# A change to a kernel

A Trainium2 kernel in raw Bass. Each change is traced through the code before it is run; then its result is given, and at the end why.

## The inputs

The reference program's inputs, by name, type and shape:

~~~text
x: float32 [128, 64, 384]
adj: int32 [128, 64, 64]
L0_gnn_W1: float32 [384, 384]
L0_gnn_b1: float32 [384]
L0_gnn_W2: float32 [384, 384]
L0_gnn_b2: float32 [384]
L0_gnn_W3: float32 [384, 384]
L0_gnn_b3: float32 [384]
L0_gnn_W4: float32 [384, 384]
L0_gnn_b4: float32 [384]
L0_ffn_g1: float32 [384]
L0_ffn_b1: float32 [384]
L0_ffn_g2: float32 [384]
L0_ffn_b2: float32 [384]
L0_ffn_Wr: float32 [384]
L0_ffn_br: float32 []
L0_ffn_Wq: float32 [384, 384]
L0_ffn_bq: float32 [384]
L0_ffn_Wk: float32 [384, 384]
L0_ffn_bk: float32 [384]
L0_ffn_Wv: float32 [384, 384]
L0_ffn_bv: float32 [384]
L0_ffn_Wo: float32 [384, 384]
L0_ffn_bo: float32 [384]
L0_ffn_Wm: float32 [384, 384]
L0_ffn_bm: float32 [384]
L0_ffn_W1: float32 [384, 1536]
L0_ffn_bf1: float32 [1536]
L0_ffn_W2: float32 [1536, 384]
L0_ffn_bf2: float32 [384]
~~~

## The kernel

This version passes the check below. Parts that the changes do not touch are left out, as marked.

~~~python
from contextlib import ExitStack
import numpy as np
import concourse.bass as bass
from concourse import mybir
F32 = mybir.dt.float32
F32R = mybir.dt.float32r
I32 = mybir.dt.int32
ALU = mybir.AluOpType
ACT = mybir.ActivationFunctionType
AX = mybir.AxisListType
P = 128
B, L, D = 128, 64, 384
C = D // P
H, DH, F = 12, 32, 1536
HC = P // DH
FC = F // P
T = 4
GT = T * P
GB = GT // L
G = B * L // GT
K = max(1, int(round(0.15 * L)))
# ... lines 22 to 34 left out
    earlier = (m[None, :] < p[:, None] % L) * 1.0
# ... lines 36 to 40 left out
def program(nc, x, adj, gW1, gb1, gW2, gb2, gW3, gb3, gW4, gb4, g1, b1, g2, b2, Wr, br, Wq, bq, Wk, bk,
# ... lines 42 to 52 left out
    with ExitStack() as ctx:
# ... lines 54 to 57 left out
        bank = [ctx.enter_context(nc.psum_tensor(f"bank{i}", [P, 512], F32)) for i in range(8)]
# ... lines 59 to 62 left out
        earlier = cst[:, 2 * P + L:2 * P + 2 * L]
# ... lines 64 to 78 left out
        g_bias = p1("g_bias", [P, D])
# ... lines 80 to 82 left out
        mhalf = p1("mhalf", [P, T])
        eps = p1("eps", [P, T])
        with ExitStack() as stage:
# ... lines 86 to 106 left out
            with nc.Block() as block:
# ... lines 108 to 117 left out
                def _(sp):
                    for dst, src in loads:
                        sp.dma_start(dst, src, allow_slow_non_contiguous=True).then_inc(loaded, 16)
                @block.vector
                def _(dve):
# ... lines 123 to 130 left out
                    for c in range(C):
# ... lines 132 to 138 left out
                        nc.vector.tensor_tensor(fold["wm"][:, c, D:D + 1], raw["wr"][:, c:c + 1], col["g1"][:, c:c + 1],
                                                ALU.mult).then_inc(made, 1)
# ... lines 141 to 157 left out
                    nc.vector.tensor_tensor(bqT[:, :], v[:, 16:16 + C], col["bq"][:, :], ALU.add).then_inc(low, 1)
# ... lines 159 to 162 left out
                    for c in range(C):
                        ins = nc.vector.tensor_scalar(bv_rows[:, c, :], picked, bvT[:, c:c + 1], None, ALU.mult)
                    ins.then_inc(placed, 1)
# ... lines 166 to 222 left out
        x_in = p1("x_in", [P, T, D])
        xn = p1("xn", [P, T, D])
        adj_in = p1("adj_in", [P, T, L], I32)
        XT = [p1(f"xt{i}", [P, C, GT], F32R) for i in range(2)]
        TT = [p1(f"tt{i}", [P, C, GT], F32R) for i in range(2)]
# ... lines 228 to 233 left out
        g_sb = p1("g_sb", [P, T, D])
        xg = p1("xg", [P, T, D])
# ... lines 236 to 238 left out
        NHT = [p1(f"nht{i}", [P, C, GT], F32R) for i in range(2)]
# ... lines 240 to 243 left out
        p_blk = p1("p_blk", [P, C, T, 2, HC * K])
        prob = kT[0:H * K, 0:GB * L].rearrange("p (b m) -> p b m", b=GB)
        scatT = kT[0:RR, GT:2 * GT].rearrange("p (t n) -> p t n", t=T)
        r_sb = kT[0:RR, 2 * GT:2 * GT + D]
        ctxT = p1("ctxT", [P, C, GB * K])
# ... lines 249 to 261 left out
        mvh = p1("mvh", [P, T, 2])
# ... lines 263 to 265 left out
        with ExitStack() as c1:
            q = {n: sem(n, c1) for n in (
                "x_loaded adj_loaded x1_stored h_stored zeroed zeroed_pool "
                "var_ready rstd_ready xn_ready xg_ready adj_read rn_ready xt_mm xt_hi xt_lo t_mm t_hi t_lo att_mm "
                "logits_ready exp_done product_ready exp2_done blocks_ready fn_mm fn_taken y_mm y_hi y_lo g_mm g_taken g_added "
# ... lines 271 to 277 stand in the diff
            NORM_STEPS, GNN_STEPS, ATTN_STEPS, POOL_STEPS = 7, 18, 15, 4
            def parts(i):
                return (slice(0, L), slice(L, P))[i]
            def over_groups(eng, both):
                both(0, None, 1)
# ... lines 283 to 287 left out
            with nc.Block() as block:
                @block.sync
                def _(sp):
                    def load(g):
                        sp.wait_ge(q["xn_ready"], g * T)
                        sp.wait_ge(q["xg_ready"], g)
                        sp.dma_start(x_in[:, :, :], x_g[g]).then_inc(q["x_loaded"], 16)
                        sp.wait_ge(q["adj_read"], g)
                        sp.dma_start(adj_in[:, :, :], adj_g[g]).then_inc(q["adj_loaded"], 16)
                    def both(a, b, nxt):
                        if nxt is not None:
                            load(nxt)
                        if b is not None:
                            sp.wait_ge(q["h_ready"], b * T + T)
                            sp.dma_start(h_g[b], y_sb[:, :, 0:D]).then_inc(q["h_stored"], 16)
                        if a is not None:
                            sp.wait_ge(q["x1_taken"], a * T + T)
                            sp.dma_start(x1_g[a], x1[:, :, :]).then_inc(q["x1_stored"], 16)
                    sp.dma_start(x_in[:, :, :], x_g[0]).then_inc(q["x_loaded"], 16)
# ... lines 307 to 311 left out
                def _(pool):
                    nc.gpsimd.memset(Fb[:, :, :], 0.0)
                    nc.gpsimd.memset(Nb[:, :, :], 0.0)
                    nc.gpsimd.memset(scat[:, :, :], 0.0)
                    nc.gpsimd.memset(gath[:, :, :], 0.0)
                    nc.gpsimd.memset(q_blk[:, :, :, :, :], 0.0)
                    nc.gpsimd.memset(p_blk[:, :, :, :, :], 0.0).then_inc(q["zeroed_pool"], 1)
# ... lines 319 to 349 stand in the diff
                def _(act):
                    def xt_hi(g):
                        for c in range(C):
                            act.wait_ge(q["xt_mm"], g * 3 + c + 1)
                            nc.scalar.copy(XT[0][:, c, :], bank[c][:, :]).then_inc(q["xt_hi"], 1)
                    def t_hi(g):
                        for c in range(C):
                            act.wait_ge(q["t_mm"], g * 3 + c + 1)
                            nc.scalar.activation(TT[0][:, c, :], bank[(3, 0, 1)[c]][:, :], ACT.Identity,
# ... lines 359 to 368 left out
                    def fn_take(g):
                        for n, (dst, b) in enumerate(((FT, 3), (NT, 0))):
                            act.wait_ge(q["fn_mm"], g * 2 + n + 1)
                            nc.scalar.copy(dst[:, :, :], bank[b][:, :]).then_inc(q["fn_taken"], 1)
                    def y_hi(g):
                        for c in range(C):
                            act.wait_ge(q["y_mm"], g * 3 + c + 1)
                            nc.scalar.copy(XT[0][:, c, :], bank[1 + c][:, :]).then_inc(q["y_hi"], 1)
                    def g_take(g, ts):
                        for t in ts:
                            act.wait_ge(q["g_mm"], g * T + t + 1)
                            nc.scalar.copy(g_sb[:, t, :], bank[t][:, 0:D]).then_inc(q["g_taken"], 1)
                    def ng_hi(g, cs):
                        for c in cs:
                            act.wait_ge(q["ng_mm"], g * 3 + c + 1)
                            nc.scalar.copy(TT[0][:, c, :], bank[c][:, :]).then_inc(q["ng_hi"], 1)
                    def nht_hi(g):
                        for c in range(C):
                            act.wait_ge(q["nht_mm"], g * 3 + c + 1)
                            nc.scalar.copy(NHT[0][:, c, :], bank[4 + c][:, :]).then_inc(q["nht_hi"], 1)
                    def wm_take(g, ts):
                        act.wait_ge(q["h_stored"], g * 16)
                        for t in ts:
                            act.wait_ge(q["wm_mm"], g * T + t + 1)
                            nc.scalar.copy(y_sb[:, t, :], bank[(7, 4, 5, 6)[t]][:, 0:WM]).then_inc(q["wm_taken"], 1)
# ... lines 394 to 396 left out
                    def k_take(g, cs):
                        for c in cs:
                            act.wait_ge(q["k_mm"], g * 3 + c + 1)
                            nc.scalar.activation(kT[:, c * GT:(c + 1) * GT], bank[(7, 4, 5)[c]][:, :], ACT.Identity,
                                                 bias=bkT[:, c:c + 1]).then_inc(q["k_taken"], 1)
# ... lines 402 to 409 left out
                    def exp_logits(g):
                        act.wait_ge(q["lg_taken"], g + 1)
                        nc.scalar.activation(prob, prob, ACT.Exp).then_inc(q["lgexp"], 1)
                    def pt_take(g):
                        act.wait_ge(q["pt_mm"], g + 1)
                        pt = bank[6][:, 0:T * H * K].rearrange("p (t c k) -> p c t k", t=T, c=C)
                        for i in range(2):
                            nc.scalar.copy(p_blk[parts(i), :, :, i, :], pt[parts(i), :, :, :]).then_inc(q["pt_taken"], 1)
                    def st_take(g):
# ... lines 419 to 425 stand in the diff
                                r = slice(h * DH, (h + 1) * DH)
                                dst = ctxT[r, :, n * 4 * K:(n + 1) * 4 * K].rearrange("p c (b k) -> p c b k", b=4)
                                ins = nc.scalar.copy(dst, pv[r, :, :, h, :])
                            ins.then_inc(q["pv_taken"], 1)
# ... lines 430 to 449 stand in the diff
                            k_take(b, (1, 2))
                        if a is not None:
                            fn_take(a)
                        if b is not None:
# ... lines 454 to 475 stand in the diff
                    dve.wait_ge(q["zeroed_pool"], 1)
                    nc.vector.memset(POOL[0][:, :, :].bitcast(F32), 0.0).then_inc(q["zeroed"], 1)
                    nc.vector.memset(POOL[1][:, :, :].bitcast(F32), 0.0).then_inc(q["zeroed"], 1)
                    dve.wait_ge(q["zeroed"], 2)
                    count = {}
                    def stepper(name, g, per, first):
                        if first:
                            count[name] = 0
                        def step(ins):
                            count[name] += 1
                            ins.then_inc(q[name], 1)
                            dve.wait_ge(q[name], g * per + count[name])
                        return step
                    def wide(a):
                        return a.unsqueeze(2).to_broadcast([a.shape[0], T, L])
                    def stat(src, into, step):
                        for t in range(T):
                            ins = nc.vector.bn_stats(stats[:, t, :], src[:, t, 0:D])
                        step(ins)
                        nc.vector.tensor_copy(order[:, :], stats[:, 0, 0:1])
# ... lines 496 to 511 stand in the diff
                                                                scalar=0.0, op0=ALU.mult, op1=ALU.add,
                                                                accum_out=small[:, 11, t:t + 1]))
                        step(nc.vector.tensor_scalar(sm(12), sm(11), beta[:, 0:1], None, ALU.add))
                        assert count["norm_step"] == NORM_STEPS, count
                    def masks(g):
                        step = stepper("gnn_step", g, GNN_STEPS, True)
# ... lines 518 to 520 left out
                        nc.vector.tensor_scalar(neg[:, 0, :, :], adj_in[:, :, :], 0, NEG, ALU.is_equal, ALU.mult)
                        step(nc.vector.tensor_scalar(neg[:, 1, :, :], adj_in[:, :, :], 1, NEG, ALU.is_equal, ALU.mult))
                        nc.vector.scalar_tensor_tensor(out=prior[:, :, :], in0=adj_in[:, :, :], scalar=6.0, in1=neg[:, 0, :, :],
                                                       op0=ALU.mult, op1=ALU.add).then_inc(q["adj_read"], 1)
# ... lines 525 to 528 left out
                    def lows(mm_bank, part, hi_sem, lo_sem, g, cs=range(C)):
                        for c in cs:
                            dve.wait_ge(q[hi_sem], g * 3 + c + 1)
                            nc.vector.tensor_tensor(part[1][:, c, :], bank[mm_bank + c][:, :], part[0][:, c, :], ALU.subtract)\
                                .then_inc(q[lo_sem], 1)
                    def t_lo(g):
                        for c in range(C):
                            dve.wait_ge(q["t_hi"], g * 3 + c + 1)
                            nc.vector.scalar_tensor_tensor(out=TT[1][:, c, :], in0=bank[(3, 0, 1)[c]][:, :], scalar=cT[:, c:c + 1],
                                                           in1=TT[0][:, c, :], op0=ALU.add, op1=ALU.subtract)\
                                .then_inc(q["t_lo"], 1)
                    def att_logits(g):
# ... lines 541 to 543 left out
                        for i in range(2):
                            r = parts(i)
                            ins = nc.vector.tensor_tensor(att_v[r, :, :], att[r, :, i * L:(i + 1) * L], wide(sm(12)[r]), ALU.add)
                        step(ins)
                        for i in range(2):
                            ins = nc.vector.scalar_tensor_tensor(out=lg[:, i, :, :], in0=att_v, scalar=1.0 / 28.0,
# ... lines 550 to 554 left out
                        nc.vector.tensor_tensor(lgf, lgf, small8[:, 0, :].unsqueeze(2).to_broadcast([P, 8, L]), ALU.subtract)\
                            .then_inc(q["logits_ready"], 1)
                    def att_product(g):
                        step = stepper("gnn_step", g, GNN_STEPS, False)
                        lgf = lg[:, :, :, :].rearrange("p a t m -> p (a t) m")
                        dve.wait_ge(q["exp_done"], g * 2 + 2)
                        nc.vector.tensor_reduce(sm(13), prior[:, :, :], AX.X, ALU.add)
                        step(nc.vector.tensor_reduce(small8[:, 1, :], lgf, AX.X, ALU.add))
                        step(nc.vector.tensor_tensor(sm(16), sm(13), small8[:, 1, 0:4], ALU.mult))
                        nc.vector.reciprocal(sm(17), small8[:, 1, 4:8])
                        step(nc.vector.reciprocal(sm(16), sm(16)))
                        step(nc.vector.tensor_tensor(prior[:, :, :], prior[:, :, :], lg[:, 0, :, :], ALU.mult))
                        step(nc.vector.tensor_tensor(prior[:, :, :], prior[:, :, :], wide(sm(16)), ALU.mult))
                        step(nc.vector.tensor_tensor(prior[:, :, :], prior[:, :, :], keep[:, 0, :, :], ALU.mult))
                        step(nc.vector.tensor_tensor(prior[:, :, :], prior[:, :, :], neg[:, 0, :, :], ALU.add))
# ... lines 570 to 572 left out
                        for i in range(2):
                            r = parts(i)
                            nc.vector.tensor_tensor(Nb[r, :, i * L:(i + 1) * L], lg[r, 1, :, :], wide(sm(17)[r]), ALU.mult)
                    def att_blocks(g):
                        step = stepper("gnn_step", g, GNN_STEPS, False)
                        dve.wait_ge(q["exp2_done"], g + 1)
                        step(nc.vector.tensor_reduce(sm(18), prior[:, :, :], AX.X, ALU.add))
                        step(nc.vector.reciprocal(sm(18), sm(18)))
                        for i in range(2):
# ... lines 582 to 595 stand in the diff
                        assert count["gnn_step"] == GNN_STEPS, count
                    def normalise_twice(g):
                        dve.wait_ge(q["rstd1_ready"], g + 1)
                        for t in range(T):
                            nc.vector.tensor_scalar(hid[:, t, :], x1[:, t, :], mvh[:, t, 0:1], small[:, 3, t:t + 1],
                                                    ALU.subtract, ALU.mult).then_inc(q["hid_ready"], 1)
                        for t in range(T):
                            dve.wait_ge(q["hid_ready"], g * T + t + 1)
                            nc.vector.tensor_scalar(nh[:, t, :], hid[:, t, :], small[:, 5, t:t + 1], None, ALU.mult)\
                                .then_inc(q["nh_ready"], 1)
                    def scores(g):
                        step = stepper("attn_step", g, ATTN_STEPS, True)
                        dve.wait_ge(q["z_exp"], g + 1)
                        step(nc.vector.tensor_scalar(sm(9), sm(8), 1.0, None, ALU.add))
                        step(nc.vector.reciprocal(sm(9), sm(9)))
                        nc.vector.tensor_tensor(diag, node.unsqueeze(1).to_broadcast([P, T, L]), wide(sm(9)), ALU.mult)\
                            .then_inc(q["score_diag"], 1)
                    def picks(g):
                        step = stepper("attn_step", g, ATTN_STEPS, False)
# ... lines 615 to 617 left out
                        nc.vector.tensor_reduce(sm(20), bc[:, :, :], AX.X, ALU.add)
                        step(nc.vector.tensor_tensor(cmp[:, 0, :, :], bc[:, :, :], node.unsqueeze(1).to_broadcast([P, T, L]), ALU.mult))
                        step(nc.vector.tensor_reduce(sm(9), cmp[:, 0, :, :], AX.X, ALU.add))
# ... lines 621 to 634 left out
                        for i in range(2):
# ... lines 636 to 641 left out
                            for t in range(T):
                                ins = nc.vector.tensor_scalar(scat[r, t, (2 * t + i) * K:(2 * t + i + 1) * K], iota[r],
                                                              small[r, 21, t:t + 1], None, ALU.is_equal)
                        ins.then_inc(q["picks_ready"], 1)
                        assert count["attn_step"] == ATTN_STEPS - 4, count
                    def unrouted(g):
                        dve.wait_ge(q["picks_ready"], g + 1)
                        for t in range(T):
                            nc.vector.scalar_tensor_tensor(out=y_sb[:, t, 0:D], in0=y_sb[:, t, 0:D], scalar=small[:, 22, t:t + 1],
                                                           in1=hid[:, t, :], op0=ALU.mult, op1=ALU.add).then_inc(q["y_ready"], 1)
# ... lines 652 to 659 left out
                    def queries(g):
                        dve.wait_ge(q["q_mm"], g + 1)
                        qp = bank[4][:, 0:C * GB * K].rearrange("p (c b k) -> p c b k", c=C, b=GB)
                        for h in range(HC):
                            r = slice(h * DH, (h + 1) * DH)
                            for c in range(C):
                                ins = nc.vector.tensor_scalar(q_blk[r, c, :, c * HC + h, :], qp[r, c, :, :], bqT[r, c:c + 1], None,
                                                              ALU.add)
                        ins.then_inc(q["q_taken"], 1)
                    mx = small8[0:H * K, 2, :]
                    def logits(g):
                        step = stepper("attn_step", g, ATTN_STEPS, False)
                        dve.wait_ge(q["lg_mm"], g + 1)
                        lgp = bank[5][0:H * K, :].rearrange("p (b m) -> p b m", b=GB)
                        step(nc.vector.tensor_reduce(mx, lgp, AX.X, ALU.max))
                        nc.vector.tensor_tensor(prob, lgp, mx.unsqueeze(2).to_broadcast([H * K, GB, L]), ALU.subtract)\
                            .then_inc(q["lg_taken"], 1)
                    def probabilities(g):
                        step = stepper("attn_step", g, ATTN_STEPS, False)
                        dve.wait_ge(q["lgexp"], g + 1)
                        step(nc.vector.tensor_reduce(mx, prob, AX.X, ALU.add))
                        step(nc.vector.reciprocal(mx, mx))
# ... lines 682 to 690 stand in the diff
                            nc.vector.tensor_tensor(y_sb[:, t, 0:D], bank[(7, 4, 5, 6)[t]][:, 0:D], y_sb[:, t, 0:D], ALU.add)\
# ... lines 692 to 706 stand in the diff
                            scores(b)
                        if a is not None:
# ... lines 709 to 732 stand in the diff
                    pe.wait_ge(q["zeroed"], 2)
                    def split(out, lhs, rhs):
                        for c in range(C):
                            for i, (a, b) in enumerate(PRODUCTS):
                                mm = nc.tensor.matmul(out, lhs[a][c], rhs[b][c], start=(c == 0 and i == 0),
# ... lines 738 to 741 left out
                    every = slice(0, GT)
                    rows = slice(0, D)
                    def tile(t):
                        return slice(t * P, (t + 1) * P)
                    def xt(g):
                        pe.wait_ge(q["x1_taken"], g * T)
# ... lines 748 to 752 left out
                    def queries_t(g):
                        pe.wait_ge(q["xt_lo"], g * 3 + 3)
                        for m in range(C):
                            split(bank[(3, 0, 1)[m]][:, :], cut(WA, tile(m)), cut(XT, every)).then_inc(q["t_mm"], 1)
                    def att(g):
                        pe.wait_ge(q["t_lo"], g * 3 + 3)
                        for t in range(T):
                            mm = split(bank[2][:, tile(t)], cut(TT, tile(t)), cut(XT, tile(t)))
# ... lines 761 to 773 left out
                    def first_g(g, ts):
                        pe.wait_ge(q["y_lo"], g * 3 + 3)
                        pe.wait_ge(q["fn_taken"], g * 2 + 2)
                        for t in ts:
                            split(bank[t][:, 0:D], cut(XT, tile(t)), cut(W3T, rows)).then_inc(q["g_mm"], 1)
                    def ng(g, cs):
                        pe.wait_ge(q["g_taken"], g * T + T)
                        for c in cs:
# ... lines 782 to 790 stand in the diff
                        pe.wait_ge(q["nh_ready"], g * T + T)
                        for c in range(C):
# ... lines 793 to 801 stand in the diff
                            pe.wait_ge(q["wm_taken"], g * T + m + 1)
                            split(bank[(7, 4, 5)[m]][:, :], cut(WK, tile(m)), cut(NHT, every)).then_inc(q["k_mm"], 1)
                    def spread(g):
                        pe.wait_ge(q["wm_taken"], g * T + 4)
                        pe.wait_ge(q["score_diag"], g + 1)
                        nc.tensor.matmul(bank[6][:, 0:T * L], same, diag, start=True, stop=True).then_inc(q["bc_mm"], 1)
                    def values(g):
                        for t in range(T):
# ... lines 810 to 813 left out
                            split(bank[(7, 4, 5, 6)[t]][:, 0:D], cut(NHT, tile(t)), cut(WV, rows)).then_inc(q["v_mm"], 1)
# ... lines 815 to 830 left out
                    def attn_logits(g):
                        pe.wait_ge(q["q_taken"], g + 1)
                        for b in range(GB):
                            for c in range(C):
                                at = c * GT + b * L
                                mm = nc.tensor.matmul(bank[5][0:H * K, b * L:(b + 1) * L], q_blk[:, c, b, :, :].rearrange("p h k -> p (h k)"),
                                                      kT[:, at:at + L], start=(c == 0), stop=(c == C - 1))
                        mm.then_inc(q["lg_mm"], 1)
                    def prob_t(g):
                        pe.wait_ge(q["prob_ready"], g + 1)
                        for t in range(T):
                            mm = nc.tensor.transpose(bank[6][:, t * H * K:(t + 1) * H * K],
                                                     kT[0:H * K, tile(t)], ident[0:H * K, 0:H * K])
                        mm.then_inc(q["pt_mm"], 1)
                    def contexts(g):
                        pe.wait_ge(q["pt_taken"], g * 2 + 2)
                        for n in range(2):
                            for c in range(C):
                                for t in range(2):
                                    at = (c * 2 + t) * 2 * HC * K
                                    mm = nc.tensor.matmul(bank[(7, 4)[n]][:, at:at + 2 * HC * K], v_sb[:, 2 * n + t, tile(c)],
                                                          p_blk[:, c, 2 * n + t, :, :].rearrange("p b k -> p (b k)"), start=True, stop=True)
                            mm.then_inc(q["pv_mm"], 1)
                    def scatter_t(g):
                        for t in range(T):
                            mm = nc.tensor.transpose(bank[6][0:RR, tile(t)], scat[:, t, :], ident)
                        mm.then_inc(q["st_mm"], 1)
                    def pooled_rows(g):
                        pe.wait_ge(q["pool_lo"], g + 1)
                        for c in range(C):
                            for i, (a, b) in enumerate(PRODUCTS):
# ... lines 862 to 868 stand in the diff
                        mm.then_inc(q["r_mm"], 1)
                    def scatter(g):
                        pe.wait_ge(q["r_taken"], g + 1)
                        pe.wait_ge(q["st_taken"], g + 1)
                        for t in range(T):
                            nc.tensor.matmul(bank[(7, 4, 5, 6)[t]][:, 0:D], scatT[:, t, :], r_sb, start=True, stop=True)\
                                .then_inc(q["out_mm"], 1)
# ... lines 876 to 888 stand in the diff
                            fn_t(a)
                        if b is not None:
# ... lines 891 to 900 stand in the diff
                            first_g(a, (2, 3))
# ... lines 902 to 920 stand in the diff
        W2S = [sb(f"w2s{i}", [P, FC, D], F32R) for i in range(2)]
        hb = sb("hb", [P, FC])
        bf2_bc = sb("bf2_bc", [P, D])
        with ExitStack() as stage:
# ... lines 925 to 930 left out
            with nc.Block() as block:
                @block.sync
                def _(sp):
                    for dst, src in ((w1_raw[:, :, :], chunks(W1)), (w2_raw[:, :, :], W2.rearrange("(c p) n -> p c n", p=P)),
                                     (g2c[:, :], column(g2)), (b2c[:, :], column(b2)), (bf1c[:, :], column(bf1)), (bf2r[:, :], row(bf2))):
                        sp.dma_start(dst, src, allow_slow_non_contiguous=True).then_inc(loaded, 16)
# ... lines 937 to 951 left out
                def _(dve):
                    nc.vector.memset(one_row[:, :], 1.0).then_inc(ones_set, 1)
                    dve.wait_ge(mults, 1)
                    for c in range(C):
                        nc.vector.tensor_scalar(w1_raw[:, c, :], w1_raw[:, c, :], g2c[:, c:c + 1], None, ALU.mult).then_inc(scaled, 1)
# ... lines 957 to 982 left out
        with ExitStack() as c2:
# ... lines 984 to 990 left out
            with nc.Block() as block:
# ... lines 992 to 1008 left out
                def _(pool):
                    nc.gpsimd.memset(half[:, :], -0.5).then_inc(q["half_set"], 1)
                    pool.wait_ge(q["half_set"], 1)
                    def power(g):
                        pool.wait_ge(q["var_ready"], g + 1)
                        nc.gpsimd.tensor_tensor(rstd[:, :], var[:, :], half[:, :], ALU.pow).then_inc(q["rstd_ready"], 1)
                    def group(g, last):
                        pool.wait_ge(q["out_taken"], g * T)
                        pool.wait_ge(q["x1_loaded"], g * 16 + 16)
                        nc.gpsimd.tensor_tensor(res[:, :, :], x1_in[:, :, :], h_in[:, :, :], ALU.add).then_inc(q["res_step"], 1)
                        pool.wait_ge(q["res_step"], g + 1)
                        nc.gpsimd.tensor_tensor(res[:, :, :], res[:, :, :], bf2_bc[:, :].unsqueeze(1).to_broadcast([P, T, D]),
                                                ALU.add).then_inc(q["res_ready"], 1)
# ... lines 1022 to 1043 left out
                def _(dve):
                    def normalise(g):
                        dve.wait_ge(q["h_loaded"], g * 16 + 16)
                        for t in range(T):
                            ins = nc.vector.bn_stats(stats[:, t, :], h_in[:, t, :])
                        ins.then_inc(q["stat_step"], 1)
                        dve.wait_ge(q["stat_step"], g * 2 + 1)
                        nc.vector.tensor_copy(order[:, :], stats[:, 0, 0:1])
                        for t in range(T):
                            ins = nc.vector.bn_aggr(mv[:, t, :], stats[:, t, :])
                        ins.then_inc(q["stat_step"], 1)
                        dve.wait_ge(q["stat_step"], g * 2 + 2)
                        nc.vector.tensor_scalar(var[:, :], mv[:, :, 1], EPS, None, ALU.add).then_inc(q["var_ready"], 1)
                    def scale_rows(g):
                        dve.wait_ge(q["n2t_mm"], g * C)
                        dve.wait_ge(q["rstd_ready"], g + 1)
                        for t in range(T):
                            ins = nc.vector.tensor_scalar(n2[:, t, :], h_in[:, t, :], mv[:, t, 0:1], rstd[:, t:t + 1],
                                                          ALU.subtract, ALU.mult)
                        ins.then_inc(q["n2_ready"], 1)
# ... lines 1064 to 1068 left out
                    def group(g, last):
                        for m in range(FC):
                            dve.wait_ge(q["gelu_done"], g * FC + m + 1)
                            if m >= R3:
                                dve.wait_ge(q["out_mm"], g * FC + m - R3 + 1)
# ... lines 1074 to 1085 left out
                        dve.wait_ge(q["out_mm"], g * FC + FC)
# ... lines 1087 to 1094 left out
                def _(pe):
# ... lines 1096 to 1115 left out
                    def down(g, k):
# ... lines 1117 to 1119 left out
                        for t in range(T):
                            ts = slice(t * P, (t + 1) * P)
# ... lines 1122 to 1124 left out
                        mm.then_inc(q["out_mm"], 1)
# ... lines 1126 to 1160 left out
~~~

## The check

Each version is built for the chip and then run in the instruction-level simulator with its race detector on. The run must end, and the outputs must be finite and agree with the reference within bounds. A version can fail by a data race, a semaphore race, a deadlock, NaN or inf, wrong values, a read of memory that it has not written, or a refusal by the build. The simulator fills memory that was never written with NaN and refuses most reads of bytes that still belong to an earlier tile. The race detector takes semaphore waits and drains, with what follows from them, as order. Queue order serves between TensorE's matmuls and transposes, except in the row-tile case below; on another engine it does not order a compute instruction's write after an earlier compute instruction's read, whatever the distance. It also counts as data races, when nothing orders them, two engines on one PSUM bank and 32-partition quadrant, reads included; two matmuls from different row tiles of one tiling mode into one bank and quadrant; and two Pool instructions in which different Q7 cores both read or both write the same 16 partitions, the cores being counted from each operand's start partition. A wait on an engine's compute instruction covers its earlier compute instructions. Most reads of SBUF or PSUM bytes last written under another tensor's name are refused, padding included.

## Change 1, to the kernel above

~~~diff
--- before.py
+++ after.py
@@ -271,7 +271,7 @@
                 "ng_mm ng_hi ng_lo x1_mm x1_taken "
                 "var1_ready rstd1_ready hid_ready nh_ready nht_mm nht_hi nht_lo wm_mm wm_taken k_mm k_taken z_exp score_diag bc_mm "
                 "bc_taken v_mm v_taken picks_ready y_ready sel_mm sel_taken pool_hi pool_lo q_mm q_taken lg_mm lg_taken lgexp "
-                "prob_ready pt_mm pt_taken pv_mm pv_taken r_mm r_taken st_mm st_taken out_mm h_ready "
+                "prob_ready pt_mm pt_taken pv_mm pv_taken pv_taken2 r_mm r_taken st_mm st_taken out_mm h_ready "
                 "norm_step gnn_step attn_step pool_step").split()}
             def sm(i, w=T):
                 return small[:, i, 0:w]
@@ -319,31 +319,38 @@
                     def rstd(g):
                         pool.wait_ge(q["var_ready"], g + 1)
                         nc.gpsimd.tensor_tensor(sm(1), sm(0), mhalf[:, :], ALU.pow).then_inc(q["rstd_ready"], 1)
+                    def rstd_twice(g):
+                        n = [0]
+                        def step(ins):
+                            n[0] += 1
+                            ins.then_inc(q["pool_step"], 1)
+                            pool.wait_ge(q["pool_step"], g * POOL_STEPS + n[0])
+                        pool.wait_ge(q["var1_ready"], g + 1)
+                        step(nc.gpsimd.tensor_tensor(sm(3), sm(2), mhalf[:, :], ALU.pow))
+                        step(nc.gpsimd.tensor_tensor(sm(4), mvh[:, :, 1], sm(3), ALU.mult))
+                        step(nc.gpsimd.tensor_tensor(sm(4), sm(4), sm(3), ALU.mult))
+                        step(nc.gpsimd.tensor_tensor(sm(4), sm(4), eps[:, :], ALU.add))
+                        nc.gpsimd.tensor_tensor(sm(5), sm(4), mhalf[:, :], ALU.pow).then_inc(q["rstd1_ready"], 1)
+                        assert n[0] == POOL_STEPS, n
+                    def x_and_bias(g):
+                        pool.wait_ge(q["x_loaded"], g * 16 + 16)
+                        pool.wait_ge(q["x1_taken"], g * T)
+                        nc.gpsimd.tensor_tensor(xg[:, :, :], x_in[:, :, :], g_bias[:, :].unsqueeze(1).to_broadcast([P, T, D]),
+                                                ALU.add).then_inc(q["xg_ready"], 1)
+                        pool.wait_ge(q["xg_ready"], g + 1)
+                    def add_g(g, ts):
+                        for t in ts:
+                            pool.wait_ge(q["g_taken"], g * T + t + 1)
+                            nc.gpsimd.tensor_tensor(xg[:, t, :], xg[:, t, :], g_sb[:, t, :], ALU.add).then_inc(q["g_added"], 1)
                     def both(a, b, nxt):
-                        if b is not None:
-                            n = [0]
-                            def step(ins):
-                                n[0] += 1
-                                ins.then_inc(q["pool_step"], 1)
-                                pool.wait_ge(q["pool_step"], b * POOL_STEPS + n[0])
-                            pool.wait_ge(q["var1_ready"], b + 1)
-                            step(nc.gpsimd.tensor_tensor(sm(3), sm(2), mhalf[:, :], ALU.pow))
-                            step(nc.gpsimd.tensor_tensor(sm(4), mvh[:, :, 1], sm(3), ALU.mult))
-                            step(nc.gpsimd.tensor_tensor(sm(4), sm(4), sm(3), ALU.mult))
-                            step(nc.gpsimd.tensor_tensor(sm(4), sm(4), eps[:, :], ALU.add))
-                            nc.gpsimd.tensor_tensor(sm(5), sm(4), mhalf[:, :], ALU.pow).then_inc(q["rstd1_ready"], 1)
-                            assert n[0] == POOL_STEPS, n
-                        if a is not None:
-                            pool.wait_ge(q["x_loaded"], a * 16 + 16)
-                            pool.wait_ge(q["x1_taken"], a * T)
-                            nc.gpsimd.tensor_tensor(xg[:, :, :], x_in[:, :, :], g_bias[:, :].unsqueeze(1).to_broadcast([P, T, D]),
-                                                    ALU.add).then_inc(q["xg_ready"], 1)
-                            pool.wait_ge(q["xg_ready"], a + 1)
-                            for t in range(T):
-                                pool.wait_ge(q["g_taken"], a * T + t + 1)
-                                nc.gpsimd.tensor_tensor(xg[:, t, :], xg[:, t, :], g_sb[:, t, :], ALU.add).then_inc(q["g_added"], 1)
+                        if a is not None:
+                            x_and_bias(a)
+                            add_g(a, (0, 1))
                         if nxt is not None:
                             rstd(nxt)
+                        if a is not None:
+                            add_g(a, (2, 3))
+                            rstd_twice(a)
                     rstd(0)
                     over_groups(pool, both)
                 @block.scalar
@@ -419,7 +426,7 @@
                         act.wait_ge(q["st_mm"], g + 1)
                         nc.scalar.copy(scatT, bank[6][0:RR, :].rearrange("p (t n) -> p t n", t=T)).then_inc(q["st_taken"], 1)
                     def pv_take(g):
-                        for n in range(2):
+                        for n in (0,):
                             act.wait_ge(q["pv_mm"], g * 2 + n + 1)
                             pv = bank[(7, 4)[n]][:, 0:C * 4 * HC * K].rearrange("p (c b h k) -> p c b h k", c=C, b=4, h=HC)
                             for h in range(HC):
@@ -430,20 +437,22 @@
                     def both(a, b, nxt):
                         if a is not None:
                             xt_hi(a)
+                        if b is not None:
+                            nht_hi(b)
+                        if a is not None:
                             t_hi(a)
                         if b is not None:
-                            nht_hi(b)
-                            wm_take(b, (0,))
+                            wm_take(b, (0, 1))
                         if a is not None:
                             exp_prior(a)
                         if b is not None:
-                            wm_take(b, (1, ))
+                            wm_take(b, (2,))
                         if a is not None:
                             exp_att(a)
                         if b is not None:
-                            wm_take(b, (2, 3))
+                            wm_take(b, (3,))
                             z_exp(b)
-                            k_take(b, (0, ))
+                            k_take(b, (0,))
                         if a is not None:
                             exp_product(a)
                         if b is not None:
@@ -454,22 +463,19 @@
                             v_take(b)
                         if a is not None:
                             y_hi(a)
+                            g_take(a, (0,))
                         if b is not None:
                             sel_take(b)
                         if a is not None:
-                            g_take(a, (0, 1))
-                        if a is not None:
-                            g_take(a, (2, 3))
+                            g_take(a, (1, 2, 3))
                         if b is not None:
                             exp_logits(b)
+                        if a is not None:
+                            ng_hi(a, range(C))
+                        if b is not None:
                             pt_take(b)
+                            pv_take(b)
                             st_take(b)
-                        if a is not None:
-                            ng_hi(a, (0, 1))
-                        if b is not None:
-                            pv_take(b)
-                        if a is not None:
-                            ng_hi(a, (2, ))
                     over_groups(act, both)
                 @block.vector
                 def _(dve):
@@ -496,16 +502,19 @@
                         for t in range(T):
                             ins = nc.vector.bn_aggr(into[:, t, :], stats[:, t, :])
                         step(ins)
-                    def normalise(g):
+                    def x_stats(g):
                         step = stepper("norm_step", g, NORM_STEPS, True)
                         dve.wait_ge(q["x_loaded"], g * 16 + 16)
                         stat(x_in, mv, step)
                         nc.vector.tensor_scalar(sm(0), mv[:, :, 1], EPS, None, ALU.add).then_inc(q["var_ready"], 1)
+                    def x_rows(g):
                         dve.wait_ge(q["rstd_ready"], g + 1)
                         dve.wait_ge(q["y_mm"], g * 3)
                         for t in range(T):
                             nc.vector.tensor_scalar(xn[:, t, :], x_in[:, t, :], mv[:, t, 0:1], small[:, 1, t:t + 1],
                                                     ALU.subtract, ALU.mult).then_inc(q["xn_ready"], 1)
+                    def shared_logit(g):
+                        step = stepper("norm_step", g, NORM_STEPS, False)
                         dve.wait_ge(q["xn_ready"], g * T + T)
                         for t in range(T):
                             step(nc.vector.tensor_tensor_reduce(out=junk, in0=xn[:, t, :], in1=u_bc[:, :], scale=1.0,
@@ -582,14 +591,15 @@
                             r = parts(i)
                             ins = nc.vector.tensor_tensor(Fb[r, :, i * L:(i + 1) * L], prior[r, :, :], wide(sm(18)[r]), ALU.mult)
                         ins.then_inc(q["blocks_ready"], 1)
-                    def x1_take(g):
-                        step = stepper("gnn_step", g, GNN_STEPS, False)
+                    def x1_take(g, ts):
                         dve.wait_ge(q["x1_stored"], g * 16)
                         dve.wait_ge(q["g_added"], g * T + T)
-                        for t in range(T):
+                        for t in ts:
                             dve.wait_ge(q["x1_mm"], g * T + t + 1)
                             nc.vector.tensor_tensor(x1[:, t, :], bank[(3, 0, 1, 2)[t]][:, 0:D], xg[:, t, :], ALU.add)\
                                 .then_inc(q["x1_taken"], 1)
+                    def x1_stats(g):
+                        step = stepper("gnn_step", g, GNN_STEPS, False)
                         dve.wait_ge(q["x1_taken"], g * T + T)
                         stat(x1, mvh, step)
                         nc.vector.tensor_scalar(sm(2), mvh[:, :, 1], EPS, None, ALU.add).then_inc(q["var1_ready"], 1)
@@ -682,9 +692,18 @@
                         nc.vector.tensor_tensor(prob, prob, mx.unsqueeze(2).to_broadcast([H * K, GB, L]), ALU.mult)\
                             .then_inc(q["prob_ready"], 1)
                         assert count["attn_step"] == ATTN_STEPS, count
-                    def merge(g):
+                    def pv_take(g):
+                        dve.wait_ge(q["pv_mm"], g * 2 + 2)
+                        pv = bank[4][:, 0:C * 4 * HC * K].rearrange("p (c b h k) -> p c b h k", c=C, b=4, h=HC)
+                        for h in range(HC):
+                            r = slice(h * DH, (h + 1) * DH)
+                            dst = ctxT[r, :, 4 * K:8 * K].rearrange("p c (b k) -> p c b k", b=4)
+                            ins = nc.vector.tensor_copy(dst, pv[r, :, :, h, :])
+                        ins.then_inc(q["pv_taken2"], 1)
+                    def row_take(g):
                         dve.wait_ge(q["r_mm"], g + 1)
                         nc.vector.tensor_tensor(r_sb, bank[5][0:RR, 0:D], r_bias[:, :], ALU.add).then_inc(q["r_taken"], 1)
+                    def merge(g):
                         dve.wait_ge(q["y_ready"], g * T + T)
                         for t in range(T):
                             dve.wait_ge(q["out_mm"], g * T + t + 1)
@@ -692,15 +711,12 @@
                                 .then_inc(q["h_ready"], 1)
                     def both(a, b, nxt):
                         if a is not None:
+                            lows(0, XT, "xt_hi", "xt_lo", a)
+                        if b is not None:
+                            lows(4, NHT, "nht_hi", "nht_lo", b)
+                        if a is not None:
                             masks(a)
-                            lows(0, XT, "xt_hi", "xt_lo", a)
-                        if b is not None:
-                            normalise_twice(b)
-                        if a is not None:
                             t_lo(a)
-                        if b is not None:
-                            lows(4, NHT, "nht_hi", "nht_lo", b)
-                        if a is not None:
                             att_logits(a)
                             att_product(a)
                         if b is not None:
@@ -709,24 +725,41 @@
                             att_blocks(a)
                         if b is not None:
                             picks(b)
+                            unrouted(b)
                         if a is not None:
                             lows(1, XT, "y_hi", "y_lo", a)
+                        if nxt is not None:
+                            x_stats(nxt)
                         if b is not None:
                             queries(b)
                             pooled(b)
-                            unrouted(b)
+                        if nxt is not None:
+                            x_rows(nxt)
+                        if b is not None:
                             logits(b)
-                        if b is not None:
                             probabilities(b)
+                        if a is not None:
+                            lows(0, TT, "ng_hi", "ng_lo", a)
                         if nxt is not None:
-                            normalise(nxt)
-                        if a is not None:
-                            lows(0, TT, "ng_hi", "ng_lo", a)
+                            shared_logit(nxt)
+                        if a is not None:
+                            x1_take(a, (0, 1))
+                        if b is not None:
+                            pv_take(b)
+                        if a is not None:
+                            x1_take(a, (2,))
+                        if b is not None:
+                            row_take(b)
+                        if a is not None:
+                            x1_take(a, (3,))
+                            x1_stats(a)
                         if b is not None:
                             merge(b)
                         if a is not None:
-                            x1_take(a)
-                    normalise(0)
+                            normalise_twice(a)
+                    x_stats(0)
+                    x_rows(0)
+                    shared_logit(0)
                     over_groups(dve, both)
                 @block.tensor
                 def _(pe):
@@ -782,9 +815,9 @@
                             for t in range(T):
                                 mm = nc.tensor.matmul(bank[c][:, tile(t)], g_sb[:, t, tile(c)], NT[:, t, :], start=True, stop=True)
                             mm.then_inc(q["ng_mm"], 1)
-                    def second_g(g):
+                    def second_g(g, ts):
                         pe.wait_ge(q["ng_lo"], g * 3 + 3)
-                        for t in range(T):
+                        for t in ts:
                             split(bank[(3, 0, 1, 2)[t]][:, 0:D], cut(TT, tile(t)), cut(W4T, rows)).then_inc(q["x1_mm"], 1)
                     def nht(g):
                         pe.wait_ge(q["h_ready"], g * T)
@@ -793,9 +826,9 @@
                             for t in range(T):
                                 mm = nc.tensor.transpose(bank[4 + c][:, tile(t)], nh[:, t, tile(c)], ident)
                             mm.then_inc(q["nht_mm"], 1)
-                    def mixed(g):
+                    def mixed(g, ts):
                         pe.wait_ge(q["nht_lo"], g * 3 + 3)
-                        for t in range(T):
+                        for t in ts:
                             split(bank[(7, 4, 5, 6)[t]][:, 0:WM], cut(NHT, tile(t)), cut(WMR, slice(0, WM))).then_inc(q["wm_mm"], 1)
                     def keys(g):
                         for m in range(C):
@@ -862,7 +895,8 @@
                                 nc.tensor.matmul(bank[5][0:RR, 0:D], POOL[a][:, c, :], WMR[b][:, c, 0:D],
                                                  start=(c == 0 and i == 0), stop=False, skip_group_check=True)
                     def context_rows(g):
-                        pe.wait_ge(q["pv_taken"], g * 2 + 2)
+                        pe.wait_ge(q["pv_taken"], g + 1)
+                        pe.wait_ge(q["pv_taken2"], g + 1)
                         for c in range(C):
                             mm = nc.tensor.matmul(bank[5][0:GB * K, 0:D], ctxT[:, c, :], WO[:, c, :], start=False,
                                                   stop=(c == C - 1), skip_group_check=True)
@@ -876,13 +910,16 @@
                     def both(a, b, nxt):
                         if a is not None:
                             xt(a)
+                        if b is not None:
+                            nht(b)
+                        if a is not None:
                             queries_t(a)
                         if b is not None:
-                            nht(b)
+                            mixed(b, (0, 1))
                         if a is not None:
                             att(a)
                         if b is not None:
-                            mixed(b)
+                            mixed(b, (2, 3))
                             keys(b)
                             spread(b)
                         if a is not None:
@@ -891,10 +928,11 @@
                             values(b)
                         if a is not None:
                             fx(a)
+                            first_g(a, (0,))
                         if b is not None:
                             gather(b)
                         if a is not None:
-                            first_g(a, (0, 1))
+                            first_g(a, (1,))
                         if b is not None:
                             picked_queries(b)
                         if a is not None:
@@ -902,19 +940,23 @@
                         if b is not None:
                             attn_logits(b)
                         if a is not None:
-                            ng(a, (0, 1))
-                        if b is not None:
+                            ng(a, range(C))
+                        if b is not None:
+                            pooled_rows(b)
                             prob_t(b)
-                            pooled_rows(b)
+                        if a is not None:
+                            second_g(a, (0, 1))
+                        if b is not None:
                             contexts(b)
                             scatter_t(b)
                         if a is not None:
-                            ng(a, (2, ))
+                            second_g(a, (2,))
                         if b is not None:
                             context_rows(b)
+                        if a is not None:
+                            second_g(a, (3,))
+                        if b is not None:
                             scatter(b)
-                        if a is not None:
-                            second_g(a)
                     over_groups(pe, both)
         phase1.close()
         W1S = [sb(f"w1s{i}", [P, C, F], F32R) for i in range(2)]
~~~

### Trace

1. The hunks in order.
 - Semaphores: `pv_taken2` is added.
 - Pool: split into `rstd_twice`, `x_and_bias`, `add_g`. `rstd_twice(a)` now ends iteration a and touches small columns 3 to 5, `mvh`, `xg` and `pool_step`.
 - ACT `pv_take`: only n=0 (bank 7).
 - ACT order: `nht_hi` before `t_hi`, `wm_take` regrouped, `g_take` split 1/3, `ng_hi` whole and before `pt_take`.
 - DVE: `normalise` split in three, `x1_take(g, ts)` split from `x1_stats`, a new `pv_take` on bank 4, `row_take` split from `merge`, `normalise_twice(a)` last, `unrouted` after `picks`.
 - PE: `second_g` and `mixed` take `ts`, and `context_rows` waits on two semaphores.
 - PE order: `nht` earlier, `first_g` 0 / 1 / 2,3, `ng` whole, `pooled_rows` before `prob_t`, `second_g` in pieces.

2. Counts. G = 8192/512 = 16 and K = round(9.6) = 10. In `norm_step`, `x_stats` resets the count and makes 2 steps. `shared_logit` then makes 4 + 1, so the assert sees 7 = `NORM_STEPS`. The stepper with `first=False` keeps the count. `x1_stats` takes the two `gnn_step` steps that `x1_take` had, and nothing else takes that semaphore in between. `rstd_twice` makes 4 steps for group g with base g*4. These match.

3. `pv_taken`: ACT increments once per group and `context_rows` waits for g+1. `pv_taken2`: DVE increments once and the wait is g+1. At g=0 both are 1, at g=15 both are 16. The DVE copy reads bank 4 after `pv_mm` reaches g*2+2, and writes `ctxT` columns 40 to 79 while ACT writes 0 to 39. The banks and bytes are disjoint. `scatter` later writes banks 7 and 4 after `context_rows` has waited for both takers. This closes.

4. Does moving `normalise_twice(a)` overwrite `hid` or `nh` while group b's readers still run? `unrouted(b)` reads `hid`, and `merge(b)` waits `y_ready` at b*T+T. `merge(b)` also waits `out_mm`, a PE increment that covers the earlier PE reads of `nh`. Both precede `normalise_twice(a)` on DVE. Its reads of `x1` and `mvh` are followed by its own waits on `hid_ready`, so `x1_take(a+1)` is ordered after them. For small column 5, Pool waits `var1_ready`, a later DVE increment that covers the earlier reads. This closes.

5. `x_in` and `xn`: `load(nxt)` waits `xn_ready` nxt*4 and `xg_ready` nxt. For nxt=1 that is 4 and 1, met by `x_rows(0)` and `x_and_bias(0)`. `x_rows(nxt)` waits `y_mm` nxt*3, which covers the PE work through `fx(a)`. `xg` is rewritten only after `x1_taken` a*T, and `x1_take` waits for all four `g_added`. This closes.

6. Is there a cycle through `x_rows(nxt)`? It needs `rstd(nxt)`, behind `add_g(a,(0,1))`, which needs `g_taken` for tiles 0 and 1. PE gives tile 0 right after `fx`, and tile 1 after `gather(b)`. ACT takes them around `sel_take(b)`. DVE has already done `picks(b)` and the y lows. `x_stats(nxt)` gives `var_ready` ahead of `queries(b)`. No cycle shows. `x1_take(a,(0,1))` needs `second_g` 0 and 1, behind `prob_t(b)`. That needs `probabilities(b)`, earlier on DVE, and `exp_logits(b)`, earlier on ACT than `ng_hi`. This closes on the printed lines.

7. Banks 0 to 3: `ng` waits `g_taken` a*4+4 before writing banks 0 to 2. `second_g` waits `ng_lo` a*3+3 before banks 3, 0, 1, 2, and bank 3 was emptied by `g_take` tile 3. `mixed` waits `nht_lo` for all three parts before banks 7, 4, 5, 6, and `nht` waited `h_ready` b*4. The interior of `gather` is left out, so its bank cannot be checked here.

8. Banks 4 to 7 in the tail of iteration a. The new PE order is `attn_logits(b)`, `ng(a, range(C))`, `pooled_rows(b)`, `prob_t(b)`. `attn_logits` writes `bank[5][0:H * K, ...]`, partitions 0 to 119, and increments `lg_mm`. DVE `logits(b)` waits `lg_mm` and reads bank 5 twice: `tensor_reduce(mx, lgp, ...)`, then `tensor_tensor(prob, lgp, ...)`, which increments `lg_taken`.
 `pooled_rows(b)` writes `bank[5][0:RR, 0:D]` with `start=(c == 0 and i == 0)`. Its only wait is `pe.wait_ge(q["pool_lo"], g + 1)`. Is that write ordered after the two reads?

9. Candidate orders for step 8.
 - `pool_lo` belongs to DVE `pooled(b)`, which stands before `x_rows(nxt)` and `logits(b)`, so it says nothing of later DVE reads.
 - `ng(a)` waits `g_taken` a*4+4. ACT's `g_take(a, (1, 2, 3))` stands before `exp_logits(b)`, the only ACT waiter on `lg_taken`, and rests on `g_mm`, from `first_g(a, (2, 3))`, which precedes `attn_logits` on PE.
 - `prob_t` waits `prob_ready`, which follows `lg_taken`, `lgexp` and the DVE multiply. Before the change `prob_t(b)` stood ahead of `pooled_rows(b)`, and that wait protected bank 5. Now it comes after.
 No wait connects `lg_taken` to `pooled_rows(b)`.

10. By hand in iteration a=1, b=0: PE issues the `lg_mm` matmuls and passes `g_taken` 8 and `pool_lo` 1 with no knowledge of DVE's two reads in `logits(b)`. DVE may still be in `x_rows(2)`, waiting for `rstd_ready`, or in the max reduction. PE then writes bank 5 over the logits. The last iteration `both(None, 15, None)` is barer still: `ng` is absent and `pooled_rows(15)` follows `attn_logits(15)` directly. The Trainium skill's PSUM page says that a TensorE write and a VectorE read on one bank and quadrant raise a collision, and that the guard must be a semaphore. Both accesses start at partition 0, so they share quadrant 0, and columns 0 to 383 overlap byte for byte.

11. Remaining places. Bank 6: `prob_t` to `contexts` waits `pt_taken` g*2+2, then `scatter_t` writes. `scatter` waits `st_taken`. `row_take` reads bank 5 after `r_mm`, and `scatter` waits `r_taken`. The bank 5 accumulation from `pooled_rows` to `context_rows` has no other `start` in bank 5 between. These close.

12. Weighing: one fault is found, the unordered bank 5 write of `pooled_rows(b)` against the reads of `logits(b)`. The missing edge holds on every schedule, in each iteration with b. Overwritten logits could also give wrong values, but the race detector meets the unordered pair first. The forecast is a data race on PSUM bank 5.

Verdict before the run: it fails with a data race (chance of passing: 4 in 100).

### Result

The version failed with a data race.

~~~text
PsumBankConflict: PSUM bank conflict (core 0): PE WRITE(bank5) and the earlier DVE READ(bank5) both use PSUM bank 5, partitions 0-31, and nothing orders them: the earlier instruction is DVE instruction #298 and engine PE is only synchronized with DVE instructions through #293.
Prior Instruction I-1253 : DVE TensorReduce wait:S[lg_mm]>=1 out=[dt.float32@small8_set+16:[[24, 120], [1, 8]]] in=[dt.float32@bank5_set:[[512, 120], [64, 8], [1, 64]]] op=AluOpType.max axis=AxisListType.X  update:S[attn_step]++1
Current Instruction I-2596 :  PE Matmult wait:S[pool_lo]>=1 out=[dt.float32@bank5_set:[[512, 96], [1, 384]]] in=[dt.float32r@wmr0_set:[[1158, 128], [1, 384]], dt.float32r@pool0_set:[[288, 128], [1, 96]]] start_tensor_calc=True stop_tensor_calc=False tile_size=(128, 128) tile_position=(0, 0) 
~~~

## Trying a fix

Step 9 already found this fault. PE's Matmult into `bank5` waits only for `pool_lo` at 1, while DVE's TensorReduce #298 reads it and PE has seen DVE only through #293. `pooled_rows` must wait for `lg_taken`, which covers both reads and keeps the new order.

~~~diff
--- before.py
+++ after.py
@@ -891,4 +891,5 @@
                     def pooled_rows(g):
                         pe.wait_ge(q["pool_lo"], g + 1)
+                        pe.wait_ge(q["lg_taken"], g + 1)
                         for c in range(C):
                             for i, (a, b) in enumerate(PRODUCTS):
~~~

`lg_taken` rises once per group, on the second DVE read of bank 5, so g + 1 orders both reads before the write. `logits(b)` needs only `lg_mm`, already issued, and `x_rows(nxt)`, whose chain through Pool rests on `first_g`, ahead on PE. No cycle shows. What remains is a second race behind the first, perhaps through an alias in left-out lines; the printed reuses of banks 4 to 7 and `ctxT` close. Chance of passing: 87 in 100.

The patched version passed the check.

The run confirms the missing edge for this check; the patched version was not run on a chip. The wait cures the fault and keeps the new order. It holds `pooled_rows(b)` back only until DVE's two reads in `logits(b)` are done; the exponential and `probabilities(b)` may still run beside it. The forecast that the reuses of banks 4 to 7 close leans partly on left-out lines, such as the interior of `gather`.

## Why change 1 failed

In the passing kernel `prob_t(b)` stood before `pooled_rows(b)`, and its `prob_ready` wait follows both bank 5 reads in `logits(b)`. That protection was a side effect of the call order.

The deciding rule comes from the check: two engines on one bank and quadrant must be ordered. The Trainium skill's PSUM page says that the hardware does not stall: overlapping accesses raise an error and can return wrong data. Here the logits can also be overwritten before they are read. A chip can be harmed, depending on timing (not run).

The trace in hindsight. Steps 8 to 10 decided it and hold. Step 1 has a false detail: `rstd_twice` does not touch `xg`, which belongs to `x_and_bias` and `add_g`, and it also reads small column 2. The verdict does not rest on it.

Some steps lean on left-out lines. Step 5 places `y_mm` without its increment printed, step 7 leaves `gather` open, step 9 places the increment of `pool_lo` in `pooled(b)`, whose body is not printed, and calls `exp_logits` the only ACT waiter on `lg_taken`, and step 10 takes the later calls of `over_groups` as given. The pass of the patched version, with one added wait, settles for this check the doubts over `gather`, the `x_rows` cycle and bank 4.

To carry over. When a reorder moves a PSUM write ahead of another PE call, list the waits of the call it passed and check whether one of them ordered the write after another engine's earlier accesses to that bank and quadrant. A wait on an increment made before those accesses does not replace it.
